# A change to a kernel

A Trainium2 kernel in raw Bass. Each change is traced through the code before it is run; then its result is given, and at the end why.

## The inputs

From the reference program:

~~~python
kernel_name = 'mk_conv_seq_d2_conv_nchw512_r4_e050a8'
~~~

The reference program's inputs, by name, type and shape:

~~~text
x: float32 [2, 128, 32, 32]
L0_conv_bn1_g: float32 [128]
L0_conv_bn1_b: float32 [128]
L0_conv_bn2_g: float32 [128]
L0_conv_bn2_b: float32 [128]
L0_conv_qw: float32 [8, 16, 16]
L0_conv_kw: float32 [8, 16, 16]
L0_conv_vw: float32 [8, 16, 16]
L0_conv_out_w: float32 [128, 128]
L0_conv_out_b: float32 [128]
L0_conv_off_dw_w: float32 [16, 1, 6, 6]
L0_conv_off_dw_b: float32 [16]
L0_conv_off_pw_w: float32 [2, 16]
L0_conv_cpb_w1: float32 [2, 32]
L0_conv_cpb_b1: float32 [32]
L0_conv_cpb_w2: float32 [32, 32]
L0_conv_cpb_b2: float32 [32]
L0_conv_cpb_w3: float32 [32, 1]
L0_conv_cpb_b3: float32 [1]
L0_conv_mlp_w1: float32 [512, 128]
L0_conv_mlp_b1: float32 [512]
L0_conv_mlp_w2: float32 [128, 512]
L0_conv_mlp_b2: float32 [128]
L1_conv_bn1_g: float32 [128]
L1_conv_bn1_b: float32 [128]
L1_conv_bn2_g: float32 [128]
L1_conv_bn2_b: float32 [128]
L1_conv_qw: float32 [8, 16, 16]
L1_conv_kw: float32 [8, 16, 16]
L1_conv_vw: float32 [8, 16, 16]
L1_conv_out_w: float32 [128, 128]
L1_conv_out_b: float32 [128]
L1_conv_off_dw_w: float32 [16, 1, 6, 6]
L1_conv_off_dw_b: float32 [16]
L1_conv_off_pw_w: float32 [2, 16]
L1_conv_cpb_w1: float32 [2, 32]
L1_conv_cpb_b1: float32 [32]
L1_conv_cpb_w2: float32 [32, 32]
L1_conv_cpb_b2: float32 [32]
L1_conv_cpb_w3: float32 [32, 1]
L1_conv_cpb_b3: float32 [1]
L1_conv_mlp_w1: float32 [512, 128]
L1_conv_mlp_b1: float32 [512]
L1_conv_mlp_w2: float32 [128, 512]
L1_conv_mlp_b2: float32 [128]
~~~

## The kernel

This version passes the check below. Parts that the changes do not touch are left out, as marked.

~~~python
from contextlib import ExitStack
import numpy as np
import concourse.bass as bass
from concourse import mybir
F32 = mybir.dt.float32
F32R = mybir.dt.float32r
BF16 = mybir.dt.bfloat16
ALU = mybir.AluOpType
ACT = mybir.ActivationFunctionType
AX_X = mybir.AxisListType.X
LAYERS, B, C, H, W = 2, 2, 128, 32, 32
G, DH = 8, 16
HW = H * W
KS, DF = 6, 4
HD = WD = 8
NKV = HD * WD
HID = 32
FF = 4 * C
OFF_SCALE = 4.0
EPS = 1e-05
PAD = H + 2
SEGS = LAYERS * B
PAIRS = G // 2
UNITS = SEGS * PAIRS
ROWS = CT = 4
STRIDES = 8
PHASES = 2 * UNITS
UNIT_STEPS = 2 * STRIDES
SEG_STEPS = PAIRS * UNIT_STEPS
ALL_STEPS = SEGS * SEG_STEPS
HALF = HW // 2
CHUNKS = HW // 128
MLP_PARTS = FF // 128
UPS = MLP_PARTS // 2
H1_BUFS = 3
H2_BUFS = 2
RING = 3
PRODUCTS = ((0, 0), (0, 1), (0, 2), (1, 0), (1, 1), (2, 0))
FY_ROWS = len(PRODUCTS) * CT
BIAS_ROWS = (FY_ROWS, FY_ROWS + 1, FY_ROWS + 2)
VEC = ["bn1_g", "bn1_b", "bn2_g", "bn2_b", "out_b", "mlp_b2", "dw_b", "w1x", "w1y", "b1", "b3"]
COLS, _at = {}, 0
for _name, _n in ([(v, 1) for v in VEC] + [("mlp_b1", 4), ("dw_w", KS * KS), ("pw", 2 * 2 * PAIRS), ("qw", 128)]
                  + [("kw", 128), ("vw", 128), ("out_w", 128), ("w2", 128), ("b2_row", 128), ("w3", STRIDES * 32),
                     ("mlp_w1", FF), ("mlp_w2", FF)]):
    COLS[_name] = (_at, _at + _n)
    _at += _n
WCOLS = _at
MLP_AT = COLS["mlp_w1"][0]
EARLY = COLS["qw"][1]
CONST, _at = {}, 0
for _name, _n in [("ident", 128), ("gridq", W), ("gridkv", 2), ("neg_x", 1), ("neg_y", CHUNKS), ("ones", 32), ("own", 2),
                  ("part", 3), ("is_bias", 1), ("own_key", 128)]:
    CONST[_name] = (_at, _at + _n)
    _at += _n
CCOLS = _at
BEFORE_SLOTS = {
    ("dve", "norm1", 0): 28, ("pe", "q", 0): 28, ("act", "q_out", 0): 28, ("dve", "conv_products", 0): 31,
    ("dve", "conv_products", 1): 32,
    ("pe", "image_t", 0): 30, ("act", "image_t_out", 0): 30, ("dve", "conv_sum", 0): 33,
    ("dve", "conv_sum", 1): 34, ("act", "conv_gelu", 0): 33, ("pe", "offset", 0): 35,
    ("act", "offset_tanh", 0): 35, ("dve", "positions", 0): 38, ("pe", "spread", 0): 37,
    ("act", "features", 0): 37, ("act", "spread_out", 0): 37, ("dve", "features_sign", 0): 40,
    ("act", "distances", 0): 39, ("act", "distances", 1): 40, ("act", "distances", 2): 41,
    ("act", "distances", 3): 42, ("dve", "hats", 0): 43, ("dve", "hats", 1): 45,
    ("dve", "hat_products", 0): 46, ("dve", "hat_products", 1): 47, ("pe", "sample", 0): 48, ("dve", "sample_out", 0): 50,
    ("pe", "keys_values", 0): 51, ("act", "keys_values_out", 0): 51,
}
AFTER_SLOTS = {
    ("pe", "attend", 0): 5, ("act", "attend_out", 0): 5, ("dve", "reciprocal", 0): 9, ("dve", "divide", 0): 12,
    ("pe", "project", 0): 12, ("dve", "residual1", 0): 14, ("pe", "mlp_up", 0): 14, ("act", "mlp_gelu", 0): 14,
    ("pe", "mlp_up", 1): 15, ("act", "mlp_gelu", 1): 15, ("pe", "mlp_down", 0): 17, ("dve", "residual2", 0): 19,
}
SOFTMAX_SLOTS = {("pe", "scores_t"): 2, ("dve", "score_max"): 4, ("act", "widen_max"): 3,
                 ("pe", "max_off"): 4, ("act", "exp"): 4}
TERMS_SLOT = 12
PROLOGUE = {
    "pe": ["q", "image_t", "offset", "spread", "u_rows"],
    "act": ["q_out", "image_t_out", "conv_gelu", "offset_tanh", "features", "spread_out"] + ["distances"] * 4,
    "dve": ["norm1", "w1y_rows", "conv_products", "conv_products", "conv_sum", "conv_sum", "positions", "features_sign",
            "fy_weights", "hats", "hats", "hidden_terms"],
}
LATE_SLOTS = {("dve", "hat_products", 0): 2, ("dve", "hat_products", 1): 2,
              ("pe", "sample", 0): 3, ("dve", "sample_out", 0): 4, ("pe", "keys_values", 0): 5,
              ("act", "keys_values_out", 0): 5}
LAST = 2 * SEGS - 1
PART = HALF // 2
TAIL_SLOTS = {
    ("dve", "invert_last", 0): 8, ("pe", "project_last", 0): 8, ("dve", "invert_last", 1): 9, ("pe", "project_last", 1): 10,
    ("dve", "residual1_last", 0): 10, ("pe", "up_last", 0): 11, ("act", "gelu_last", 0): 11,
    ("dve", "residual1_last", 1): 12, ("pe", "up_last", 1): 12, ("act", "gelu_last", 1): 12,
    ("pe", "down_last", 0): 13, ("dve", "residual2_last", 0): 13, ("pe", "down_last", 1): 14,
    ("dve", "residual2_last", 1): 14,
}
QK_STRIDE = 6
def plan():
    at = {e: {} for e in ("pe", "act", "dve")}
    parts = {}
    for (engine, stage, part) in list(BEFORE_SLOTS) + list(AFTER_SLOTS):
        parts[engine, stage] = max(parts.get((engine, stage), 0), part + 1)
    def put(engine, step, stage, n):
        at[engine].setdefault(step, []).append((stage, n))
    for engine, stages in PROLOGUE.items():
        for k, stage in enumerate(stages):
            put(engine, -1, stage, stages[:k].count(stage))
    for (engine, stage, n), step in LATE_SLOTS.items():
        put(engine, step, stage, n)
    put("pe", 20, "u_rows", 1)
    put("dve", 21, "fy_weights", 1)
    for half in range(2 * SEGS):
        end = SEG_STEPS * (half // 2 + 1) - STRIDES * (1 - half % 2)
        for (engine, stage, part), step in AFTER_SLOTS.items():
            if half < LAST or stage == "attend":
                put(engine, end + step, stage, parts[engine, stage] * half + part)
    for (engine, stage, part), step in TAIL_SLOTS.items():
        put(engine, ALL_STEPS + step, stage, part)
    for phase in range(PHASES):
        for (engine, stage), step in SOFTMAX_SLOTS.items():
            put(engine, STRIDES * (phase + 1) + step, stage, phase)
    for unit in range(1, UNITS):
        put("dve", UNIT_STEPS * (unit - 1) + TERMS_SLOT, "hidden_terms", unit)
    for seg in range(1, SEGS):
        for (engine, stage, part), step in BEFORE_SLOTS.items():
            put(engine, SEG_STEPS * (seg - 1) + step, stage, parts[engine, stage] * seg + part)
    return at
PLAN = plan()
LAST_STEP = max(max(at) for at in PLAN.values())
RELEASES = {"up_last": MLP_PARTS, "spread": 2, "keys_values": 5, "attend": 2, "mlp_up": 2}
RING_STAGES = ("u_rows", "q", "image_t", "offset", "spread", "sample", "keys_values", "scores_t", "attend",
               "project", "mlp_up", "mlp_down", "up_last")
def ring():
    free = list(range(RING))
    place, filled, emptied = {}, [0] * RING, [0] * RING
    def fill(stage, n):
        pair = free.pop(0)
        before = emptied[pair]
        filled[pair] += 1
        emptied[pair] += RELEASES.get(stage, 1)
        place[stage, n] = (pair, filled[pair], before, emptied[pair])
        return pair
    second = None
    for step in range(-1, LAST_STEP + 1):
        first = fill("z", 2 * step) if 0 <= step < ALL_STEPS else None
        behind, second = second, fill("z", 2 * step + 1) if 0 <= step < ALL_STEPS else None
        free += [pair for pair in (behind, first) if pair is not None]
        for stage, n in PLAN["pe"].get(step, []):
            if (stage, n) == ("attend", LAST):
                behind = fill(stage, n)
            elif stage in RING_STAGES:
                free.append(fill(stage, n))
            if (stage, n) == ("mlp_down", LAST - 1):
                free.append(behind)
    return place
PLACE = ring()
def build(nc, x_in, consts, weights, x_out, features_dram, fy_dram, reciprocals_dram):
    with ExitStack() as ctx:
        def sb(name, shape, dt=F32):
            return ctx.enter_context(nc.sbuf_tensor(name, shape, dt))
        def ps(name, n):
            return ctx.enter_context(nc.psum_tensor(name, [128, n], F32))
        def sem(name):
            return ctx.enter_context(nc.semaphore(name))
        const = sb("const", [128, CCOLS])
        wts = [sb(f"wts{l}", [128, WCOLS]) for l in range(LAYERS)]
        x = [sb(f"x{b}", [128, HW]) for b in range(B)]
        scale = sb("scale", [128, LAYERS, 2])
        work = sb("work", [128, HW])
        xn = xn2 = attended = work
        qpad = [sb(f"qpad{p}", [128, PAD, PAD]) for p in range(2)]
        image_t = sb("image_t", [128, CHUNKS, C])
        conv_prod = sb("conv_prod", [128, NKV, KS * KS])
        conv = sb("conv", [128, NKV])
        conv_act = sb("conv_act", [128, NKV])
        tanh = sb("tanh", [128, 2, PAIRS])
        coord = sb("coord", [128, 4, 2 * PAIRS])
        pos = sb("pos", [128, 2 * PAIRS, W])
        pos_log = pos_abs = sb("pos_abs", [128, 2 * PAIRS, W])
        feat = pos_sign = sb("pos_sign", [128, 2 * PAIRS, W])
        fy_part = [sb(f"fy_part{s}", [128, PAIRS, W], BF16) for s in range(3)]
        fy_rest = sb("fy_rest", [128, PAIRS, W])
        hat_x = sb("hat_x", [128, 512])
        big = sb("big", [128, MLP_PARTS * HW])
        mlp_h = big[:].rearrange("p (c n) -> p c n", n=HW)
        hat_y = big[:].rearrange("p (k n) -> p k n", k=CHUNKS)
        bilinear = hat_y
        att_sum = sb("att_sum", [128, HW])
        att_den = sb("att_den", [128, HW])
        packed_sums = sb("packed_sums", [128, G * HALF // 128])
        key_y = work[:, 0:512]
        sampled = sb("sampled", [128, 2, NKV])
        keys_t = [sb(f"keys_t{p}", [128, PAIRS, 128]) for p in range(2)]
        values = [sb(f"values{p}", [128, C]) for p in range(2)]
        hxy = [sb(f"hxy{p}", [128, 2, CT, STRIDES, W]) for p in range(2)]
        hx, hy = [hxy[p][:, 0] for p in range(2)], [hxy[p][:, 1] for p in range(2)]
        fy = [sb(f"fy{p}", [128, STRIDES, PAIRS, H], BF16) for p in range(2)]
        h1 = [sb(f"h1_{k}", [128, CT, HALF]) for k in range(H1_BUFS)]
        h2 = [[sb(f"h2_{j}{k}", [128, ROWS // 2, HALF]) for k in range(H2_BUFS)] for j in range(2)]
        w1y_of_key = sb("w1y_of_key", [128, 128])
        u_full = sb("u_full", [128, 128])
        u_rest = sb("u_rest", [128, 128])
        u_part = [sb(f"u_part{s}", [128, 128], BF16) for s in range(3)]
        u_rows = [sb(f"u_rows{l}", [128, 128], BF16) for l in range(LAYERS)]
        neg_max = [sb(f"neg_max{k}", [128, CHUNKS]) for k in range(2)]
        neg_max_wide = sb("neg_max_wide", [128, CHUNKS, NKV], F32R)
        ident_r = sb("ident_r", [128, 128], F32R)
        probs = sb("probs", [128, PAIRS, HW])
        pairs = [ps(f"pair{k}", HW) for k in range(RING)]
        scores = [ps(f"scores{k}", HALF) for k in range(2)]
        const_loaded = sem("const_loaded")
        x_loaded = [sem(f"x_loaded{b}") for b in range(B)]
        early_loaded = [sem(f"early_loaded{l}") for l in range(LAYERS)]
        late_loaded = [sem(f"late_loaded{l}") for l in range(LAYERS)]
        setup_done = sem("setup_done")
        borders_zeroed = sem("borders_zeroed")
        ones_set = sem("ones_set")
        ones_stored = sem("ones_stored")
        xn_ready = sem("xn_ready")
        conv_multiplied = [sem(f"conv_multiplied{k}") for k in range(2)]
        conv_ready = sem("conv_ready")
        gelu_ready = sem("gelu_ready")
        pos_ready = sem("pos_ready")
        logs_ready = sem("logs_ready")
        feat_ready = sem("feat_ready")
        feat_stored = sem("feat_stored")
        fy_ready = sem("fy_ready")
        fy_stored = sem("fy_stored")
        hats_ready = sem("hats_ready")
        hat_x_ready = sem("hat_x_ready")
        bilinear_ready = [sem(f"bilinear_ready{k}") for k in range(2)]
        distances_ready = sem("distances_ready")
        feat_loaded = [sem(f"feat_loaded{p}") for p in range(2)]
        fy_loaded = sem("fy_loaded")
        terms_ready = sem("terms_ready")
        w1y_ready = sem("w1y_ready")
        u_ready = sem("u_ready")
        pair_filled = [sem(f"pair_filled{k}") for k in range(RING)]
        pair_emptied = [sem(f"pair_emptied{k}") for k in range(RING)]
        h1_ready = sem("h1_ready")
        h1_used = sem("h1_used")
        bias_added = sem("bias_added")
        qk_added = sem("qk_added")
        scores_copied = sem("scores_copied")
        max_widened = sem("max_widened")
        max_taken_off = sem("max_taken_off")
        exp_ready = sem("exp_ready")
        sums_packed = sem("sums_packed")
        reciprocal_ready = sem("reciprocal_ready")
        reciprocals_stored = sem("reciprocals_stored")
        reciprocals_spread = sem("reciprocals_spread")
        attended_ready = sem("attended_ready")
        x1_ready = sem("x1_ready")
        xn2_ready = sem("xn2_ready")
        last_sums_ready = sem("last_sums_ready")
        last_inverted = sem("last_inverted")
        last_projected = sem("last_projected")
        last_xn2_ready = sem("last_xn2_ready")
        last_up = sem("last_up")
        last_down = sem("last_down")
        last_out_ready = sem("last_out_ready")
        out_stored = sem("out_stored")
        dve_order = sem("dve_order")
        act_order = sem("act_order")
        def w(l, name):
            a, b = COLS[name]
            return wts[l][:, a:b]
        def cst(name):
            a, b = CONST[name]
            return const[:, a:b]
        def bank(h):
            return slice(HALF * h, HALF * (h + 1))
        def last(part):
            return slice(HALF + PART * part, HALF + PART * (part + 1))
        def part_of(part):
            return slice(PART * part, PART * (part + 1))
        def pair_of(stage, n):
            return pairs[PLACE[stage, n][0]]
        def wait_filled(engine, stage, n):
            pair, filled, _, _ = PLACE[stage, n]
            engine.wait_ge(pair_filled[pair], filled)
        def wait_emptied(engine, stage, n):
            pair, _, _, emptied = PLACE[stage, n]
            engine.wait_ge(pair_emptied[pair], emptied)
        def conv_product(engine, seg, oy):
            q = qpad[seg % 2][:]
            taps = w(seg // B, "dw_w").rearrange("p (a k) -> p a k", a=1).broadcast_to([128, WD, KS * KS])\
                .rearrange("p o (a b) -> p o a b", a=KS)
            window = bass.AP(tensor=q.tensor, offset=q.offset + DF * oy * PAD,
                             ap=[q.ap[0], [DF, WD], [PAD, KS], [1, KS]])
            out = conv_prod[:, WD * oy:WD * (oy + 1)].rearrange("p o (a b) -> p o a b", a=KS)
            return engine.tensor_tensor(out, window, taps, ALU.mult)
        block = ctx.enter_context(nc.Block())
        @block.sync
        def _(sp):
            def invert_sums(half):
                pair, _, _, emptied = PLACE["attend", half]
                sp.wait_ge(pair_emptied[pair], emptied - 1)
                n = packed_sums[:].shape[1]
                den = att_den[:, bank(half % 2)]
                src = bass.AP(tensor=den.tensor, offset=den.offset, ap=[[DH * den.ap[0][0], G], [n, HALF // n], [1, n]])
                sp.dma_start(packed_sums[:], src).then_inc(sums_packed, 16)
                sp.wait_ge(reciprocal_ready, half + 1)
                r = reciprocals_dram[half]
                sp.dma_start(bass.AP(tensor=r.tensor, offset=r.offset, ap=[[n, 128], [1, n]]), packed_sums[:])\
                    .then_inc(reciprocals_stored, 16)
                sp.wait_ge(reciprocals_stored, 16 * (half + 1))
                src = bass.AP(tensor=r.tensor, offset=r.offset, ap=[[HALF, G], [0, DH], [1, HALF]])
                sp.dma_start(den, src).then_inc(reciprocals_spread, 16)
            def store_features(seg):
                sp.wait_ge(feat_ready, seg + 1)
                sp.dma_start(features_dram[seg].rearrange("c u k q -> k (c u) q"), feat[:]).then_inc(feat_stored, 16)
            def store_fy(seg, parts):
                for k, (part, _) in enumerate(PRODUCTS):
                    if part in parts:
                        sp.wait_ge(fy_ready, 3 * seg + part + 1)
                        sp.dma_start(fy_dram[seg, k], fy_part[part][:].rearrange("p u q -> p (u q)")).then_inc(fy_stored, 16)
            def load_features(unit):
# ... lines 317 to 324 left out
                for r in range(ROWS):
                    src = bass.AP(tensor=f.tensor, offset=f.offset + n * r,
                                  ap=[[0, HID], [PAIRS * 2 * NKV * W, 2], [1, n]])
                    sp.dma_start(hxy[p][HID * r:HID * (r + 1)].rearrange("p a c t q -> p a (c t q)"), src)\
                        .then_inc(feat_loaded[p], 16)
            def load_fy(seg):
                sp.wait_ge(fy_stored, 16 * len(PRODUCTS) * (seg + 1))
                sp.wait_ge(ones_stored, 16)
                if seg >= 2:
                    wait_filled(sp, "z", 2 * SEG_STEPS * (seg - 1) - 1)
                n = STRIDES * PAIRS * H
                f = fy_dram[seg]
                for r in range(ROWS):
                    src = bass.AP(tensor=f.tensor, offset=f.offset + CT * n * r, ap=[[ROWS * CT * n, 8], [n, CT], [1, n]])
                    sp.dma_start(fy[seg % 2][32 * r:32 * (r + 1)].rearrange("p t u q -> p (t u q)"), src)\
                        .then_inc(fy_loaded, 16)
            def store_out(half):
                b, h = half // 2 % B, half % 2
                wait_emptied(sp, "mlp_down", half)
                sp.dma_start(x_out[b][:, bank(h)], x[b][:, bank(h)]).then_inc(out_stored, 16)
            sp.dma_start(x[0][:], x_in[0]).then_inc(x_loaded[0], 16)
# ... lines 346 to 352 left out
            n = STRIDES * PAIRS * H
            rows = bass.AP(tensor=fy_dram.tensor, offset=fy_dram.offset + len(PRODUCTS) * ROWS * CT * n,
                           ap=[[128 * n, SEGS], [1, 32 * n]])
            sp.dma_start(rows, fy[0][:].rearrange("p t u q -> p (t u q)")).then_inc(ones_stored, 16)
# ... lines 357 to 376 left out
        def _(pool):
            for p in range(2):
                pool.memset(qpad[p][:], 0.0).then_inc(borders_zeroed, 1)
            pool.memset(fy[0][:], 1.0).then_inc(ones_set, 1)
        @block.scalar
        def _(act):
            def relu2(g, j):
                wait_filled(act, "z", 2 * g + j)
                if g >= H2_BUFS:
                    act.wait_ge(bias_added, g - H2_BUFS + 1 + j)
                emptied("z", 2 * g + j, act.activation(h2[j][g % H2_BUFS][:].rearrange("p r n -> p (r n)"),
                                                       pair_of("z", 2 * g + j)[:], ACT.Relu))
            def copy_scores(phase):
                unit, h = phase // 2, phase % 2
                seg = unit // PAIRS
                act.wait_ge(bias_added, STRIDES * (phase + 1) + 1)
                act.wait_ge(qk_added, phase + 1)
                if seg:
                    wait_filled(act, "attend", 2 * (seg - 1) + h)
                act.activation(probs[:, unit % PAIRS, bank(h)], scores[phase % 2][:], ACT.Identity, bias=w(seg // B, "b3"))\
                    .then_inc(scores_copied, 1)
            def ordered(ins):
                ordered.n += 1
                ins.then_inc(act_order, 1)
                act.wait_ge(act_order, ordered.n)
            ordered.n = 0
            def emptied(stage, n, ins):
                ins.then_inc(pair_emptied[PLACE[stage, n][0]], 1)
            def q_out(seg):
                if seg < 2:
                    act.wait_ge(borders_zeroed, 2)
                wait_filled(act, "q", seg)
                inner = qpad[seg % 2][:, 1:H + 1, 1:W + 1]
                emptied("q", seg, act.activation(inner, pair_of("q", seg)[:].rearrange("p (y x) -> p y x", y=H), ACT.Copy))
            def image_t_out(seg):
                wait_filled(act, "image_t", seg)
                emptied("image_t", seg, act.activation(image_t[:].rearrange("p k c -> p (k c)"), pair_of("image_t", seg)[:],
                                                       ACT.Copy))
            def conv_gelu(seg):
                act.wait_ge(conv_ready, 2 * (seg + 1))
                act.activation(conv_act[:], conv[:], ACT.Gelu, bias=w(seg // B, "dw_b")).then_inc(gelu_ready, 1)
            def offset_tanh(seg):
                wait_filled(act, "offset", seg)
                emptied("offset", seg, act.activation(tanh[:].rearrange("p c u -> p (c u)"),
                                                      pair_of("offset", seg)[:, 0:2 * PAIRS], ACT.Tanh))
            def features(seg):
                act.wait_ge(pos_ready, seg + 1)
                ordered(act.activation(pos_abs[:], pos[:], ACT.Abs))
                if seg:
                    act.wait_ge(feat_stored, 16 * seg)
                    act.wait_ge(fy_ready, 3 * seg)
                act.activation(pos_sign[:], pos[:], ACT.Sign).then_inc(logs_ready, 1)
                act.activation(pos_log[:], pos_abs[:], ACT.Ln, bias=1.0).then_inc(logs_ready, 1)
            def spread_out(seg):
                wait_filled(act, "spread", seg)
                here = pair_of("spread", seg)
                emptied("spread", seg, act.activation(hat_x[:], here[:, bank(0)], ACT.Abs, bias=cst("neg_x")))
                emptied("spread", seg, act.activation(key_y, here[:, bank(1)], ACT.Copy))
            def distances(n):
                wait_emptied(act, "spread", n // 4)
                for k in (2 * (n % 4), 2 * (n % 4) + 1):
                    act.activation(hat_y[:, k], key_y, ACT.Abs, bias=cst("neg_y")[:, k:k + 1]).then_inc(distances_ready, 1)
            def attend_out(half):
                wait_filled(act, "attend", half)
                here, h = pair_of("attend", half), half % 2
                emptied("attend", half, act.activation(att_den[:, bank(h)], here[:, bank(0)], ACT.Copy))
                emptied("attend", half, act.activation(att_sum[:, bank(h)], here[:, bank(1)], ACT.Copy))
            def keys_values_out(seg):
                wait_filled(act, "keys_values", seg)
                here = pair_of("keys_values", seg)
                for u in range(PAIRS):
                    rows = slice(32 * u, 32 * (u + 1))
                    emptied("keys_values", seg, act.activation(keys_t[seg % 2][rows, u], here[rows, 0:128], ACT.Copy,
                                                               scale=DH ** -0.5))
                emptied("keys_values", seg, act.activation(values[seg % 2][:], here[:, HALF:HALF + C], ACT.Copy))
            def widen_max(phase):
                wait_emptied(act, "scores_t", phase)
                if phase:
                    act.wait_ge(max_taken_off, phase)
                act.activation(neg_max_wide[:], neg_max[phase % 2][:].unsqueeze(2).broadcast_to([128, CHUNKS, NKV]), ACT.Copy)\
                    .then_inc(max_widened, 1)
            def exp(phase):
                unit, h = phase // 2, phase % 2
                act.wait_ge(max_taken_off, phase + 1)
                act.activation(probs[:, unit % PAIRS, bank(h)], scores[phase % 2][:], ACT.Exp, bias=w(unit // PAIRS // B, "b3"))\
                    .then_inc(exp_ready, 1)
            def mlp_gelu(n):
                half, part = n // UPS, n % UPS
                wait_filled(act, "mlp_up", n)
                for k in range(2):
                    c = 2 * part + k
                    emptied("mlp_up", n, act.activation(mlp_h[:, c, bank(half % 2)], pair_of("mlp_up", n)[:, bank(k)], ACT.Gelu,
                                                        bias=w(half // 2 // B, "mlp_b1")[:, c:c + 1]))
            def gelu_last(part):
                for c in range(MLP_PARTS):
                    act.wait_ge(last_up, MLP_PARTS * part + c // 2 * 2 + 2)
                    emptied("up_last", part, act.activation(mlp_h[:, c, last(part)], pair_of("up_last", part)[:, PART * c:PART * (c + 1)],
                                                            ACT.Gelu, bias=w(LAYERS - 1, "mlp_b1")[:, c:c + 1]))
            stages = {"q_out": q_out, "gelu_last": gelu_last, "image_t_out": image_t_out, "conv_gelu": conv_gelu,
                      "offset_tanh": offset_tanh, "features": features, "spread_out": spread_out,
                      "distances": distances, "attend_out": attend_out,
                      "keys_values_out": keys_values_out, "exp": exp, "widen_max": widen_max,
                      "mlp_gelu": mlp_gelu}
            act.wait_ge(setup_done, 1)
            ordered(act.activation(conv_act[:, 0:1], keys_t[0][:, 0, 0:1], ACT.Gelu))
# ... lines 482 to 497 left out
        def _(dve):
            def ordered(ins):
                ordered.n += 1
                ins.then_inc(dve_order, 1)
                dve.wait_ge(dve_order, ordered.n)
            ordered.n = 0
            def emptied(stage, n, ins):
                ins.then_inc(pair_emptied[PLACE[stage, n][0]], 1)
            def first_layer(g):
                unit, h, t = g // UNIT_STEPS, g // STRIDES % 2, g % STRIDES
                if g >= H1_BUFS:
                    dve.wait_ge(h1_used, g - H1_BUFS + 1)
                if g % UNIT_STEPS == 0:
                    dve.wait_ge(terms_ready, 2 * (unit + 1))
                ys = slice(H // 2 * h, H // 2 * (h + 1))
                dve.tensor_tensor(h1[g % H1_BUFS][:].rearrange("p c (y x) -> p c y x", x=W),
                                  hx[unit % 2][:, :, t].unsqueeze(2).broadcast_to([128, CT, H // 2, W]),
                                  hy[unit % 2][:, :, t, ys].unsqueeze(3).broadcast_to([128, CT, H // 2, W]), ALU.max)\
                    .then_inc(h1_ready, 1)
            def norm1(seg):
                l, b = seg // B, seg % B
                if seg < B:
                    dve.wait_ge(x_loaded[b], 16)
                else:
                    for h in range(2):
                        wait_emptied(dve, "mlp_down", 2 * (seg - B) + h)
                if seg:
                    dve.wait_ge(distances_ready, CHUNKS * seg)
                dve.tensor_scalar(xn[:], x[b][:], scale[:, l, 0:1], w(l, "bn1_b"), ALU.mult, ALU.add)\
                    .then_inc(xn_ready, 1)
            def conv_products(n):
                seg, part = n // 2, n % 2
                wait_emptied(dve, "q", seg)
                for oy in range(HD // 2 * part, HD // 2 * (part + 1)):
                    conv_product(dve, seg, oy).then_inc(conv_multiplied[part], 1)
            def conv_sum(n):
                seg, part = n // 2, n % 2
                dve.wait_ge(conv_multiplied[part], HD // 2 * (seg + 1))
                if seg >= 1:
                    dve.wait_ge(gelu_ready, seg)
                s = slice(NKV // 2 * part, NKV // 2 * (part + 1))
                dve.tensor_reduce(conv[:, s], conv_prod[:, s], AX_X, ALU.add).then_inc(conv_ready, 1)
            def positions(seg):
                wait_emptied(dve, "offset", seg)
                if seg >= 1:
                    wait_filled(dve, "spread", seg - 1)
                    dve.wait_ge(logs_ready, 2 * seg)
                for xy in range(2):
# ... lines 546 to 567 left out
            def w1y_rows(l):
                dve.wait_ge(late_loaded[l], 16)
                if l:
                    wait_filled(dve, "u_rows", l - 1)
                dve.tensor_scalar(w1y_of_key[:], cst("own_key"), w(l, "w1y"), None, ALU.mult).then_inc(w1y_ready, 1)
            def fy_weights(l):
                wait_filled(dve, "u_rows", l)
                ins = dve.scalar_tensor_tensor(out=u_full[:], in0=w(l, "b2_row"), scalar=cst("is_bias"),
# ... lines 576 to 589 left out
            def hats(n):
                dve.wait_ge(distances_ready, CHUNKS // 2 * (n + 1))
                if n % 2 == 0:
                    dve.tensor_scalar(hat_x[:], hat_x[:], 1.0, 1.0, ALU.min, ALU.subtract).then_inc(hat_x_ready, 1)
                    dve.wait_ge(hat_x_ready, n // 2 + 1)
                y = hat_y[:, 4 * (n % 2):4 * (n % 2) + 4]
                dve.tensor_scalar(y, y, 1.0, 1.0, ALU.min, ALU.subtract).then_inc(hats_ready, 1)
            def hat_products(n):
                seg, part = n // 2, n % 2
                dve.wait_ge(hats_ready, 2 * seg + 1 + part)
                for k in range(CHUNKS // 2 * part, CHUNKS // 2 * (part + 1)):
                    dve.tensor_tensor(bilinear[:, k], hat_y[:, k], hat_x[:], ALU.mult).then_inc(bilinear_ready[part], 1)
            def sample_out(seg):
                wait_filled(dve, "sample", seg)
                if seg >= 1:
                    wait_filled(dve, "keys_values", seg - 1)
                emptied("sample", seg, dve.tensor_tensor(
                    sampled[:], pair_of("sample", seg)[:, 0:128].rearrange("p (h k) -> p h k", h=2),
                    cst("own").unsqueeze(2).broadcast_to([128, 2, NKV]), ALU.mult))
            def hidden_terms(unit):
                l, p = unit // PAIRS // B, unit % 2
                dve.wait_ge(feat_loaded[p], 16 * ROWS * (unit // 2 + 1))
                dve.tensor_scalar(hx[p], hx[p], w(l, "w1x"), w(l, "b1"), ALU.mult, ALU.add).then_inc(terms_ready, 1)
                dve.tensor_scalar(hy[p], hy[p], w(l, "w1y"), -1.0, ALU.mult, ALU.mult).then_inc(terms_ready, 1)
            def score_max(phase):
                wait_filled(dve, "scores_t", phase)
                if phase >= 2:
                    dve.wait_ge(max_widened, phase - 1)
                emptied("scores_t", phase, dve.tensor_reduce(
                    neg_max[phase % 2][:], pair_of("scores_t", phase)[:, 0:HALF].rearrange("p (n j) -> p n j", j=NKV), AX_X,
                    ALU.max, negate=True))
            def reciprocal(half):
                dve.wait_ge(sums_packed, 16 * (half + 1))
                dve.reciprocal(packed_sums[:], packed_sums[:]).then_inc(reciprocal_ready, 1)
            def divide(half):
                here = bank(half % 2)
                dve.wait_ge(reciprocals_spread, 16 * (half + 1))
                wait_emptied(dve, "attend", half)
                if half // 2 + 1 < SEGS:
                    dve.wait_ge(distances_ready, CHUNKS * (half // 2 + 2))
                dve.tensor_tensor(attended[:, here], att_sum[:, here], att_den[:, here], ALU.mult).then_inc(attended_ready, 1)
            def residual1(half):
                l, b, here = half // 2 // B, half // 2 % B, bank(half % 2)
                wait_filled(dve, "project", half)
                emptied("project", half, dve.scalar_tensor_tensor(
                    out=x[b][:, here], in0=pair_of("project", half)[:, 0:HALF], scalar=w(l, "out_b"), in1=x[b][:, here],
                    op0=ALU.add, op1=ALU.add))
                wait_emptied(dve, "project", half)
                dve.tensor_scalar(xn2[:, here], x[b][:, here], scale[:, l, 1:2], w(l, "bn2_b"), ALU.mult, ALU.add)\
                    .then_inc(xn2_ready, 1)
            def residual2(half):
                l, b, here = half // 2 // B, half // 2 % B, bank(half % 2)
                wait_filled(dve, "mlp_down", half)
                emptied("mlp_down", half, dve.scalar_tensor_tensor(
                    out=x[b][:, here], in0=pair_of("mlp_down", half)[:, 0:HALF], scalar=w(l, "mlp_b2"), in1=x[b][:, here],
                    op0=ALU.add, op1=ALU.add))
            def invert_last(part):
                here = pair_of("attend", LAST)
                dve.wait_ge(last_sums_ready, 1)
                dve.reciprocal(att_den[:, last(part)], here[:, part_of(part)]).then_inc(last_inverted, 1)
                dve.wait_ge(last_inverted, part + 1)
                wait_filled(dve, "attend", LAST)
                emptied("attend", LAST, dve.tensor_tensor(attended[:, last(part)], here[:, last(part)], att_den[:, last(part)],
                                                          ALU.mult))
            def residual1_last(part):
                dve.wait_ge(last_projected, part + 1)
                here = x[B - 1][:, last(part)]
                ordered(dve.scalar_tensor_tensor(out=here, in0=scores[part][:, 0:PART], scalar=w(LAYERS - 1, "out_b"),
                                                 in1=here, op0=ALU.add, op1=ALU.add))
                dve.tensor_scalar(xn2[:, last(part)], here, scale[:, LAYERS - 1, 1:2], w(LAYERS - 1, "bn2_b"), ALU.mult, ALU.add)\
                    .then_inc(last_xn2_ready, 1)
            def residual2_last(part):
                dve.wait_ge(last_down, part + 1)
                here = x[B - 1][:, last(part)]
                dve.scalar_tensor_tensor(out=here, in0=scores[part][:, 0:PART], scalar=w(LAYERS - 1, "mlp_b2"),
                                         in1=here, op0=ALU.add, op1=ALU.add).then_inc(last_out_ready, 1)
            def set_up(l):
                dve.wait_ge(early_loaded[l], 16)
                for k, name in ((0, "bn1_g"), (1, "bn2_g")):
                    ordered(dve.tensor_scalar(scale[:, l, k:k + 1], w(l, name), float(1.0 / np.sqrt(1.0 + EPS)), None,
                                              ALU.mult))
            stages = {"norm1": norm1, "conv_sum": conv_sum, "positions": positions, "fy_weights": fy_weights,
                      "features_sign": features_sign, "hats": hats, "w1y_rows": w1y_rows, "conv_products": conv_products,
                      "hat_products": hat_products, "sample_out": sample_out, "hidden_terms": hidden_terms,
                      "score_max": score_max, "divide": divide, "reciprocal": reciprocal,
                      "residual1": residual1, "residual2": residual2, "invert_last": invert_last,
                      "residual1_last": residual1_last, "residual2_last": residual2_last}
            ordered(dve.memset(keys_t[0][:], 0.0))
# ... lines 678 to 690 left out
        def _(pe):
            def key_rows(r):
                return slice(32 * r, 32 * (r + 1))
            def z_of(g, r):
                return pair_of("z", 2 * g + r // 2)[:, bank(r % 2)]
            def correction(g, r, **flags):
                unit, h, t = g // UNIT_STEPS, g // STRIDES % 2, g % STRIDES
                y = fy[unit // PAIRS % 2][key_rows(r), t, unit % PAIRS, H // 2 * h:H // 2 * (h + 1)]
                return pe.matmul(z_of(g, r), u_rows[unit // PAIRS // B][key_rows(r)],
                                 y.unsqueeze(2).broadcast_to([32, H // 2, W]), **flags)
            def corrections(g):
                if g:
                    correction(g - 1, 2, start=False, stop=True)
                    filled("z", 2 * (g - 1) + 1, correction(g - 1, 3, start=False, stop=True))
                if g < ALL_STEPS:
                    unit = g // UNIT_STEPS
                    if g % UNIT_STEPS == 0:
                        pe.wait_ge(fy_loaded, 16 * ROWS * (unit // PAIRS + 1))
                        pe.wait_ge(u_ready, unit // PAIRS // B + 1)
                    turn("z", 2 * g)
                    correction(g, 0, start=True, stop=False)
                    correction(g, 1, start=True, stop=False)
            def layer2(g):
                l = g // UNIT_STEPS // PAIRS // B
                turn("z", 2 * g + 1)
                pe.wait_ge(h1_ready, g + 1)
                for r in range(ROWS):
                    for c in range(CT):
                        ins = pe.matmul(z_of(g, r)[32 * c:32 * (c + 1)], w(l, "w2")[key_rows(r), key_rows(r)],
                                        h1[g % H1_BUFS][key_rows(r), c], start=r >= 2, stop=r < 2)
                    if r == 1:
                        filled("z", 2 * g, ins)
                ins.then_inc(h1_used, 1)
# ... lines 724 to 737 left out
            def queries_keys(phase):
                unit, h = phase // 2, phase % 2
                seg, u = unit // PAIRS, unit % PAIRS
                wait_emptied(pe, "keys_values", seg)
                for c in range(CT):
                    k = slice(32 * c, 32 * (c + 1))
                    ins = pe.matmul(scores[phase % 2][k], keys_t[seg % 2][:, u, k],
                                    qpad[seg % 2][:, 1 + H // 2 * h:1 + H // 2 * (h + 1), 1:W + 1],
                                    start=False, stop=False, skip_group_check=True)
                ins.then_inc(qk_added, 1)
            def turn(stage, n):
                pair, _, before, _ = PLACE[stage, n]
                if before:
                    pe.wait_ge(pair_emptied[pair], before)
            def filled(stage, n, ins):
                ins.then_inc(pair_filled[PLACE[stage, n][0]], 1)
            def u_of_layer(l):
                pe.wait_ge(late_loaded[l], 16)
                pe.wait_ge(w1y_ready, l + 1)
                turn("u_rows", l)
                filled("u_rows", l, pe.matmul(pair_of("u_rows", l)[:, 0:128], w1y_of_key[:], w(l, "w2"), start=True, stop=True))
            def q(seg):
                pe.wait_ge(xn_ready, seg + 1)
                turn("q", seg)
                for h in range(2):
                    ins = pe.matmul(pair_of("q", seg)[:, bank(h)], w(seg // B, "qw"), xn[:, bank(h)], start=True, stop=True)
                filled("q", seg, ins)
            def image_transpose(seg):
                turn("image_t", seg)
                for k in range(CHUNKS):
                    s = slice(128 * k, 128 * (k + 1))
                    ins = pe.transpose(pair_of("image_t", seg)[:, s], xn[:, s], cst("ident"))
                filled("image_t", seg, ins)
            def offset(seg):
                pe.wait_ge(gelu_ready, seg + 1)
                turn("offset", seg)
                pw = w(seg // B, "pw").rearrange("p (h n) -> p h n", h=2)
                for h in range(2):
                    ins = pe.matmul(pair_of("offset", seg)[NKV * h:NKV * (h + 1), 0:2 * PAIRS], conv_act[:], pw[:, h],
                                    start=True, stop=True)
                filled("offset", seg, ins)
            def spread(seg):
                pe.wait_ge(pos_ready, seg + 1)
                turn("spread", seg)
                for n in range(2 * PAIRS):
                    ins = pe.matmul(pair_of("spread", seg)[:, 128 * n:128 * (n + 1)],
                                    coord[:, 3, n:n + 1].broadcast_to([128, 128]), cst("ident"), start=True, stop=True)
                filled("spread", seg, ins)
            def sample(seg):
                wait_emptied(pe, "image_t", seg)
                for k in range(2):
                    pe.wait_ge(bilinear_ready[k], 4 * (seg + 1))
                turn("sample", seg)
                for k in range(CHUNKS):
                    for u in range(PAIRS):
                        ins = pe.matmul(pair_of("sample", seg)[32 * u:32 * (u + 1), 0:128],
                                        image_t[:, k, 32 * u:32 * (u + 1)],
                                        bilinear[:, k, 128 * u:128 * (u + 1)], start=k == 0, stop=k == CHUNKS - 1)
                filled("sample", seg, ins)
            def keys_values(seg):
                wait_emptied(pe, "sample", seg)
                turn("keys_values", seg)
                s = sampled[:].rearrange("p h k -> p (h k)")
                here = pair_of("keys_values", seg)
                pe.matmul(here[:, 0:128], w(seg // B, "kw"), s, start=True, stop=True)
                filled("keys_values", seg, pe.matmul(here[:, HALF:HALF + C], s, w(seg // B, "vw"), start=True, stop=True))
            def scores_transpose(phase):
                unit, h = phase // 2, phase % 2
                pe.wait_ge(scores_copied, phase + 1)
                turn("scores_t", phase)
                for k in range(CHUNKS // 2):
                    s = slice(128 * k, 128 * (k + 1))
                    ins = pe.transpose(pair_of("scores_t", phase)[:, s], probs[:, unit % PAIRS, bank(h)][:, s], cst("ident"))
                filled("scores_t", phase, ins)
            def max_off(phase):
                pe.wait_ge(max_widened, phase + 1)
                for k in range(CHUNKS // 2):
                    ins = pe.matmul(scores[phase % 2][:, 128 * k:128 * (k + 1)],
                                    neg_max_wide[:, 2 * k:2 * (k + 1)].rearrange("p n j -> p (n j)"),
                                    ident_r[:], start=False, stop=True, skip_group_check=True)
                ins.then_inc(max_taken_off, 1)
            def attend(half):
                seg, h = half // 2, half % 2
                pe.wait_ge(exp_ready, 2 * PAIRS * (seg + 1) - 1 + h)
                turn("attend", half)
                for k, of in enumerate((lambda u: cst("ones"), lambda u: values[seg % 2][:, 32 * u:32 * (u + 1)])):
                    for u in range(PAIRS):
                        ins = pe.matmul(pair_of("attend", half)[32 * u:32 * (u + 1), bank(k)], of(u),
                                        probs[:, u, bank(h)], start=True, stop=True)
                    if half == LAST and k == 0:
                        ins.then_inc(last_sums_ready, 1)
                filled("attend", half, ins)
            def project(half):
                pe.wait_ge(attended_ready, half + 1)
                turn("project", half)
                filled("project", half, pe.matmul(pair_of("project", half)[:, 0:HALF], w(half // 2 // B, "out_w"),
                                                  attended[:, bank(half % 2)], start=True, stop=True))
            def mlp_up(n):
                half, part = n // UPS, n % UPS
                pe.wait_ge(xn2_ready, half + 1)
                turn("mlp_up", n)
                for k in range(2):
                    c = 2 * part + k
                    ins = pe.matmul(pair_of("mlp_up", n)[:, bank(k)], w(half // 2 // B, "mlp_w1")[:, 128 * c:128 * (c + 1)],
                                    xn2[:, bank(half % 2)], start=True, stop=True)
                filled("mlp_up", n, ins)
            def mlp_down(half):
                turn("mlp_down", half)
                for part in range(UPS):
                    wait_emptied(pe, "mlp_up", UPS * half + part)
                for c in range(MLP_PARTS):
                    ins = pe.matmul(pair_of("mlp_down", half)[:, 0:HALF], w(half // 2 // B, "mlp_w2")[:, 128 * c:128 * (c + 1)],
                                    mlp_h[:, c, bank(half % 2)], start=c == 0, stop=c == MLP_PARTS - 1)
                filled("mlp_down", half, ins)
            def project_last(part):
                pair, _, _, emptied = PLACE["attend", LAST]
                pe.wait_ge(pair_emptied[pair], emptied - 1 + part)
                pe.wait_ge(exp_ready, PHASES - 1 + part)
                pe.matmul(scores[part][:, 0:PART], w(LAYERS - 1, "out_w"), attended[:, last(part)], start=True, stop=True,
                          skip_group_check=True).then_inc(last_projected, 1)
            def up_last(part):
                pe.wait_ge(last_xn2_ready, part + 1)
                turn("up_last", part)
                for c in range(MLP_PARTS):
                    pe.matmul(pair_of("up_last", part)[:, PART * c:PART * (c + 1)], w(LAYERS - 1, "mlp_w1")[:, 128 * c:128 * (c + 1)],
                              xn2[:, last(part)], start=True, stop=True, skip_group_check=True).then_inc(last_up, 1)
            def down_last(part):
                pair, _, _, emptied = PLACE["up_last", part]
                for c in range(MLP_PARTS):
                    pe.wait_ge(pair_emptied[pair], emptied - MLP_PARTS + 1 + c)
                    ins = pe.matmul(scores[part][:, 0:PART], w(LAYERS - 1, "mlp_w2")[:, 128 * c:128 * (c + 1)],
                                    mlp_h[:, c, last(part)], start=c == 0, stop=c == MLP_PARTS - 1, skip_group_check=True)
                ins.then_inc(last_down, 1)
            stages = {"project_last": project_last, "up_last": up_last, "down_last": down_last, "u_rows": u_of_layer, "q": q, "image_t": image_transpose, "offset": offset, "spread": spread,
                      "sample": sample, "keys_values": keys_values, "scores_t": scores_transpose, "max_off": max_off,
                      "attend": attend, "project": project, "mlp_up": mlp_up, "mlp_down": mlp_down}
            pe.wait_ge(const_loaded, 16)
            pe.wait_ge(early_loaded[0], 16)
# ... lines 876 to 892 left out
def lay_out_weights(get):
    out = np.zeros((128, WCOLS), np.float32)
    def put(name, a):
        lo, hi = COLS[name]
        out[:, lo:hi] = np.reshape(a, (128, hi - lo))
    for name in ("bn1_g", "bn1_b", "bn2_g", "bn2_b", "out_b", "mlp_b2"):
        put(name, get(name))
    put("dw_b", np.tile(get("off_dw_b"), G))
    put("w1x", np.tile(get("cpb_w1")[0], ROWS))
    put("w1y", np.tile(get("cpb_w1")[1], ROWS))
    put("b1", np.tile(get("cpb_b1"), ROWS))
    put("b2_row", np.broadcast_to(np.tile(get("cpb_b2"), CT), (128, 128)))
    put("b3", np.tile(get("cpb_b3"), 128))
    put("mlp_b1", get("mlp_b1").reshape(MLP_PARTS, 128).T)
    put("dw_w", np.tile(get("off_dw_w").reshape(DH, KS * KS), (G, 1)))
# ... lines 908 to 932 left out
    def put(name, a):
        lo, hi = CONST[name]
        out[:, lo:hi] = a
# ... lines 936 to 953 left out
def kernel(**inputs):
# ... lines 955 to 962 left out
    args = [nc.dram_tensor(n, a.shape, F32, kind="ExternalInput").ap() for n, a in arrays.items()]
    out = nc.dram_tensor("out_dram", (B, C, HW), F32, kind="ExternalOutput").ap()
    features = nc.dram_tensor("features_dram", (SEGS, 2, PAIRS, 2 * NKV, W), F32, kind="Internal").ap()
    fy_rows = nc.dram_tensor("fy_dram", (SEGS, 8, 128, PAIRS * H), BF16, kind="Internal").ap()
    reciprocals = nc.dram_tensor("reciprocals_dram", (2 * SEGS, G, HALF), F32, kind="Internal").ap()
# ... lines 968 to 971 left out
~~~

## The check

Each version is built for the chip and then run in the instruction-level simulator with its race detector on. The run must end, and the outputs must be finite and agree with the reference within bounds. A version can fail by a data race, a semaphore race, a deadlock, NaN or inf, wrong values, a read of memory that it has not written, or a refusal by the build. The simulator fills memory that was never written with NaN and refuses most reads of bytes that still belong to an earlier tile. The race detector takes semaphore waits and drains, with what follows from them, as order. Queue order serves between TensorE's matmuls and transposes, except in the row-tile case below; on another engine it does not order a compute instruction's write after an earlier compute instruction's read, whatever the distance. It also counts as data races, when nothing orders them, two engines on one PSUM bank and 32-partition quadrant, reads included; two matmuls from different row tiles of one tiling mode into one bank and quadrant; and two Pool instructions in which different Q7 cores both read or both write the same 16 partitions, the cores being counted from each operand's start partition. A wait on an engine's compute instruction covers its earlier compute instructions. Most reads of SBUF or PSUM bytes last written under another tensor's name are refused, padding included.

## Change 1, to the kernel above

~~~diff
--- before.py
+++ after.py
@@ -58,21 +58,21 @@
     ("dve", "norm1", 0): 28, ("pe", "q", 0): 28, ("act", "q_out", 0): 28, ("dve", "conv_products", 0): 31,
     ("dve", "conv_products", 1): 32,
     ("pe", "image_t", 0): 30, ("act", "image_t_out", 0): 30, ("dve", "conv_sum", 0): 33,
-    ("dve", "conv_sum", 1): 34, ("act", "conv_gelu", 0): 33, ("pe", "offset", 0): 35,
-    ("act", "offset_tanh", 0): 35, ("dve", "positions", 0): 38, ("pe", "spread", 0): 37,
+    ("dve", "conv_sum", 1): 34, ("act", "conv_gelu", 0): 33, ("pe", "offset", 0): 36,
+    ("act", "offset_tanh", 0): 36, ("dve", "positions", 0): 38, ("pe", "spread", 0): 37,
     ("act", "features", 0): 37, ("act", "spread_out", 0): 37, ("dve", "features_sign", 0): 40,
     ("act", "distances", 0): 39, ("act", "distances", 1): 40, ("act", "distances", 2): 41,
     ("act", "distances", 3): 42, ("dve", "hats", 0): 43, ("dve", "hats", 1): 45,
     ("dve", "hat_products", 0): 46, ("dve", "hat_products", 1): 47, ("pe", "sample", 0): 48, ("dve", "sample_out", 0): 50,
-    ("pe", "keys_values", 0): 51, ("act", "keys_values_out", 0): 51,
+    ("pe", "keys_values", 0): 52, ("act", "keys_values_out", 0): 52,
 }
 AFTER_SLOTS = {
-    ("pe", "attend", 0): 5, ("act", "attend_out", 0): 5, ("dve", "reciprocal", 0): 9, ("dve", "divide", 0): 12,
-    ("pe", "project", 0): 12, ("dve", "residual1", 0): 14, ("pe", "mlp_up", 0): 14, ("act", "mlp_gelu", 0): 14,
-    ("pe", "mlp_up", 1): 15, ("act", "mlp_gelu", 1): 15, ("pe", "mlp_down", 0): 17, ("dve", "residual2", 0): 19,
+    ("pe", "attend", 0): 6, ("act", "attend_out", 0): 6, ("dve", "reciprocal", 0): 10, ("dve", "divide", 0): 13,
+    ("pe", "project", 0): 13, ("dve", "residual1", 0): 15, ("pe", "mlp_up", 0): 15, ("act", "mlp_gelu", 0): 15,
+    ("pe", "mlp_up", 1): 16, ("act", "mlp_gelu", 1): 16, ("pe", "mlp_down", 0): 18, ("dve", "residual2", 0): 20,
 }
-SOFTMAX_SLOTS = {("pe", "scores_t"): 2, ("dve", "score_max"): 4, ("act", "widen_max"): 3,
-                 ("pe", "max_off"): 4, ("act", "exp"): 4}
+SOFTMAX_SLOTS = {("pe", "scores_t"): 3, ("dve", "score_max"): 5, ("act", "widen_max"): 4,
+                 ("pe", "max_off"): 5, ("act", "exp"): 5}
 TERMS_SLOT = 12
 PROLOGUE = {
     "pe": ["q", "image_t", "offset", "spread", "u_rows"],
~~~

### Trace

1. The diff, hunk by hunk.
- BEFORE_SLOTS: `offset` and `offset_tanh` go 35→36, `keys_values` and `keys_values_out` go 51→52.
- AFTER_SLOTS: every slot goes up by one (attend 6, reciprocal 10, divide 13, project 13, residual1 15, mlp_up 15/16, mlp_down 18, residual2 20).
- SOFTMAX_SLOTS: scores_t 3, score_max 5, widen_max 4, max_off 5, exp 5.
- Touched indirectly: the order of `PLAN`, the pair assignment in `PLACE`, and the waits on `pair_filled` and `pair_emptied`. No shape, buffer or operand changes. `put("pe", 20, "u_rows", 1)` and `put("dve", 21, "fy_weights", 1)` stay.

2. Ring mechanics. Each step pops `first` (z 2g) and `second` (z 2g+1), then frees the older `behind` and `first`, and only then fills the stages. z 2g is completed inside `layer2(g)` at `if r == 1`, while z 2g+1 is completed by `corrections(g+1)`. So a stage of step g comes after `layer2(g)`. The PE driver loop is left out, but the ring frees `first` before the stages and holds `second`, which matches that order and no order with stages ahead of layer2. After one ring stage in step s, free = [first, stage pair]. Step s+1 then gives z 2(s+1) the former and z 2(s+1)+1 the stage pair. Hence `layer2(s+1)` waits in `turn("z", 2*(s+1)+1)` for the emptier of that stage.

3. BEFORE hunk: offset at 36. Does it collide or block? PE step 35 now holds scores_t(3) (8·4+3). Step 36's `layer2` needs score_max(3), at DVE step 37. `first_layer(37)` needs h1_used ≥ 35, which layer2(34) supplies. Then offset fills, and ACT 36 runs widen_max(3), then offset_tanh. PE 37 runs max_off(3), then spread, which waits for positions at DVE 38. `first_layer(38)` needs h1_used ≥ 36, which is there. ACT 37 runs exp(3), then features. The chain closes.

4. BEFORE hunk: keys_values at 52. scores_t(5) is at 51 and score_max(5) at DVE 53, where `first_layer(53)` needs h1_used ≥ 51, given by layer2(50). keys_values needs sample_out, at DVE 50. Its values are first used at step 64 or later. This closes.

5. AFTER hunk. For half 0, end = 56: attend 62, after exp(6) at 61, meets `exp_ready` ≥ 7. Reciprocal is 66, divide and project 69, residual1 and mlp_up 71, mlp_up 72, mlp_down 74, residual2 76. For half 1: attend 70 after exp(7) at 69, and mlp_down 82. No ring stage shares a step with scores_t at 67 or 75.
DVE 69 runs divide(0) before score_max(7), since plan() puts AFTER first. Divide waits for the reciprocals' DMA chain and for attend(0), which PE passed at 62, so PE 68 may wait on it without a cycle through those printed lines. The order of SP's stages is left out.
DVE 76 runs residual2(0) before hidden_terms(5), and the put order keeps that.

6. Buffers in `work`. divide(0) writes `attended` after `distances_ready` ≥ 16. norm1(2), at 92, waits for mlp_down of both halves, whose residual2 slots are 76 and 84. No new overlap appears. copy_scores for unit 4 waits on `attend`, so `probs` is guarded.

7. Tail. attend(LAST) is at 262, after exp(31) at 261. mlp_down(6) is at 266. `behind` has been overwritten with None by then, so `free.append(behind)` puts None at the back: does a later pop take it? At that point free = [B, A, None]; up_last at 267 pops B and up_last at 268 pops A. None is never popped. The pair A of mlp_down(6) is emptied by residual2(6) at DVE 268, put ahead of residual1_last(1). This closes.

8. SOFTMAX hunk near the unmoved u_rows slots. Phase 1 has scores_t(1) at PE 8·2+3 = 19 and score_max(1) at DVE 8·2+5 = 21. Before the change they were 18 and 20. Now `fy_weights(1)` is also at DVE 21. Which comes first? In plan(), `put("dve", 21, "fy_weights", 1)` runs before the loop over phases, so the list for DVE 21 is fy_weights(1), then score_max(1).

9. Waits. `fy_weights(l)` begins with `wait_filled(dve, "u_rows", l)`, printed. u_rows(1) is filled by PE in the stages of step 20, after layer2(20). What does layer2(20) wait for? Step 19 ends with free = [first19, S], where S is the pair of scores_t(1). Step 20 gives z40 = first19 and z41 = S. PLACE["z", 41]'s `before` includes the one release of scores_t(1). `layer2(20)` starts with `turn("z", 41)`, so it needs `emptied("scores_t", 1, ...)`, which only score_max(1) issues.

10. The cycle. PE: layer2(20) waits for score_max(1), and u_rows(1) stands behind it. DVE: fy_weights(1) waits for u_rows(1), and score_max(1) stands behind it. Can anything else raise either count? S's other releases are already counted in `before`. The filled count of u_rows(1)'s pair (the one of z39) includes u_rows(1) itself. z39 is only the fill before it. No third engine breaks it; ACT's widen_max(1) at 20 waits on score_max(1) as well.

11. Cross-check with the old slots: score_max(1) was at DVE 20, ahead of fy_weights at 21, and PE 19's layer2 waited on it; u_rows at PE 20 was then reachable. The one-step shift alone creates the cycle, and it depends on no timing.

12. Weighing. Steps 3 to 7 show no race before this point. The stall comes in the first segment, at step 20, on every schedule. The remaining doubt is the left-out PE loop: stages placed ahead of layer2 would avoid the cycle, but ring() fits layer2 ahead of the stages. The forecast is a deadlock between PE and DVE.

Verdict before the run: it deadlocks (chance of passing: 8 in 100).

### Result

The version deadlocked.

~~~text
DeadlockException: Deadlock detected!
simulate(): machine quiescent with 17 timeline(s) still parked — deadlock:
  core 0 I-100: parked on SemWait { wait: SyncWait { sync_type: semaphore, id: 139, ant_name: Some("h1_ready"), wait_mode: sem_ge_imm, wait_value: Some(32), wait_reg: None }, receive_overhead_ns: 0 }
  core 0 I-11982: parked on SemWait { wait: SyncWait { sync_type: semaphore, id: 96, ant_name: Some("barrier_Pool_Activation_PE_DVE_SP_gather"), wait_mode: sem_ge_imm, wait_value: Some(4), wait_reg: None }, receive_overhead_ns: 8 }
  core 0 I-2487: parked on SemWait { wait: SyncWait { sync_type: semaphore, id: 134, ant_name: Some("pair_filled1"), wait_mode: sem_ge_imm, wait_value: Some(18), wait_reg: None }, receive_overhead_ns: 7 }
[cut]
~~~

## Trying a fix

Step 10 of the trace found this fault. In the third parked line, `pair_filled1` at 18 is the wait of `fy_weights(1)`: `u_rows(1)` takes pair 1 as its 18th fill. The first line, `h1_ready` at 32, is likely SP's `load_features(3)`, held up behind DVE.

~~~diff
--- before.py
+++ after.py
@@ -107,5 +107,5 @@
         put(engine, step, stage, n)
     put("pe", 20, "u_rows", 1)
-    put("dve", 21, "fy_weights", 1)
+    put("dve", 22, "fy_weights", 1)
     for half in range(2 * SEGS):
         end = SEG_STEPS * (half // 2 + 1) - STRIDES * (1 - half % 2)
~~~

score_max(1) at DVE 21 now empties the pair that layer2(20) needs, so u_rows(1) is filled before DVE waits for it at 22. layer2(21) then waits for fy_weights(1), while first_layer(22) needs only h1_used of 20, given by layer2(19). The two-step lag is that of scores_t and score_max. No pair assignment moves. A fault at a later step, or in a left-out driver line, remains the small risk. Chance of passing: 88 in 100.

The patched version passed the check.

The run confirms that one later slot for `fy_weights` ends the deadlock, with the rest of the change kept; it was not run on a chip. The patch cures the fault and gives up the old slot 21. Moving that `put` below the phase loop would also place score_max(1) first. That `fy_weights(1)` releases the pair of u_rows(1), that SP's `load_features(3)` is the other waiter, and that each engine's loop takes a step's stages in list order rest on left-out lines.

## Why change 1 failed

The rule comes from the code: each engine runs its stages in `PLAN` order, and every wait blocks what follows it on that engine. Before the change score_max(1) stood at DVE 20, a step ahead of fy_weights(1), so the order of the `put` calls did not matter.

A chip would hang too: the cycle consists of real semaphore waits, and the Trainium skill's page "Debugging Trainium Hangs" lists unsatisfiable waits as a cause (not run).

The trace in hindsight. The forecast was right, and by the real cause. Steps 8 to 10 decided it, and they hold. The order in step 2, `layer2` before the stages, was inferred from `ring()` because the driver loop is left out; the result fits it, which answers the doubt of step 12. The later places in steps 3 to 7 are supported by the patched version, which passed with the same slots there.

To carry over. When stage slots in a static schedule shift, re-derive the order of the stages on each engine, also where two land on one step, and check whether an earlier stage's wait depends, directly or through another engine, on something that a later stage of the same engine releases or signals.
